# DLRM embedding lookup, pairwise feature products and three-layer top network

A Trainium2 kernel in raw Bass, and a series of changes to it. Each change is traced through the code, then its result is given.

The kernel scores 512 samples in four tiles of 128. Five small tables are looked up on the tensor engine: each is split into three bf16 parts, multiplied by a one-hot matrix into `gram`, and copied by `act` into `cols`, while the other tables' rows are gathered by `pool`, transposed into `turned` and copied to `cols` by `act` and `dve`. For each tile `gram_units` forms the feature products in four units of eight `q` values, and `move_units` on `act` (quadrants 0 and 1) and `dve` (quadrants 2 and 3) copies them into `pairs` for the layers. All order between engines comes from semaphores: `unit_done` and `unit_moved` alternate two places in `gram`, and `found`, `found_copied` and the `ready` counts govern the two-slot lookup buffers.

## The inputs

The reference program's inputs, by name, type and shape:

~~~text
r_dense_features: float32 [512, 128]
ids: int32 [512, 26]
tbl_0: float32 [1000, 128]
tbl_1: float32 [12500, 128]
tbl_2: float32 [1000, 128]
tbl_3: float32 [1000, 128]
tbl_4: float32 [125000, 128]
tbl_5: float32 [1000, 128]
tbl_6: float32 [12500, 128]
tbl_7: float32 [1000, 128]
tbl_8: float32 [12500, 128]
tbl_9: float32 [12500, 128]
tbl_10: float32 [1250, 128]
tbl_11: float32 [1250, 128]
tbl_12: float32 [1250, 128]
tbl_13: float32 [1250, 128]
tbl_14: float32 [12500, 128]
tbl_15: float32 [1250, 128]
tbl_16: float32 [1250, 128]
tbl_17: float32 [1000, 128]
tbl_18: float32 [12500, 128]
tbl_19: float32 [1250, 128]
tbl_20: float32 [1000, 128]
tbl_21: float32 [1250, 128]
tbl_22: float32 [12500, 128]
tbl_23: float32 [1250, 128]
tbl_24: float32 [1000, 128]
tbl_25: float32 [1000, 128]
W_top1: float32 [607, 512]
b_top1: float32 [512]
W_top2: float32 [512, 256]
b_top2: float32 [256]
W_top3: float32 [256, 1]
~~~

## The kernel

This version passes the check below.

~~~python
from contextlib import ExitStack
import concourse.bass as bass
from concourse import mybir
F32 = mybir.dt.float32
BF16 = mybir.dt.bfloat16
F16 = mybir.dt.float16
I32 = mybir.dt.int32
U32 = mybir.dt.uint32
ALU = mybir.AluOpType
ACT = mybir.ActivationFunctionType
P = 128
Q = 32
QUADS = P // Q
SLOTS = 32
GROUP = 4
RESIDENT = 5
PARTS = 3
BANKS = 2
CHUNKS = 7
def dlrm_tower(nc, dense, ids, small_ids, small, tables, w1_dense, w1_pairs, w2, vectors, out):
    B, D = dense.shape
    F = len(small) + 1 + len(tables)
    TILES = B // P
    N1, N2 = w1_dense.shape[2], w2.shape[2]
    C1, C2 = N1 // P, N2 // P
    PITCH = P
    G = QUADS * CHUNKS
    GROUPS = [range(g, min(g + GROUP, F)) for g in range(RESIDENT, F, GROUP)]
    NG = len(GROUPS)
    UNITS = 4
    UQ = Q // UNITS
    LAST = TILES - 1
    V = small[0].shape[0]
    VP = next(p for p in range(P, 0, -1) if V % p == 0)
    VC = V // VP
    assert C1 == 4 and NG - 3 + 1 == C1 and C2 == 2 and D == P and F <= G and QUADS * G <= PITCH and NG == 6 and TILES * P == 512 and V <= 2048
    with ExitStack() as ctx:
        def sb(name, shape, dt=F32):
            return ctx.enter_context(nc.sbuf_tensor(name, shape, dt))
        def ps(name, shape):
            return ctx.enter_context(nc.psum_tensor(name, shape, F32))
        def sem(name):
            return ctx.enter_context(nc.semaphore(name))
        ids_sb = sb("ids_sb", [P, TILES, F - 1], I32)
        dense_sb = sb("dense_sb", [P, TILES, D])
        rows = sb("rows", [P, TILES, len(tables), D])
        cols = sb("cols", [P, TILES, P, SLOTS])
        pairs = sb("pairs", [P, 2, CHUNKS, P])
        identity = sb("identity", [P, P])
        table = sb("table", [VP, RESIDENT, VC, D])
        residue = sb("residue", [VP, VC, D])
        parts = sb("parts", [VP, 2, PARTS, VC, D], BF16)
        onehot = sb("onehot", [VP, 2, VC, TILES * P], BF16)
        ids_wide = sb("ids_wide", [P, 2, TILES * P], I32)
        ids16 = sb("ids16", [P, 2, TILES * P], F16)
        row_index = sb("row_index", [VP, VC], I32)
        row_number = sb("row_number", [VP, VC])
        w1d = sb("w1d", [P, 2, N1])
        w1ds = sb("w1ds", [P, N1])
        w1p = sb("w1p", [P, CHUNKS, N1])
        w2s = sb("w2s", [P, C1, N2])
        vec = sb("vec", [P, C1 + C2 + C2])
        h1 = sb("h1", [P, C1, P])
        h2 = sb("h2", [P, C2, P])
        y = sb("y", [1, B])
        b1, b2, w3 = vec[:, 0:C1], vec[:, C1:C1 + C2], vec[:, C1 + C2:C1 + 2 * C2]
        y_tiles = y[:, :].rearrange("o (q k t) -> o t k q", k=QUADS, t=TILES)
        turned = ps("turned", [P, BANKS, GROUP, P])
        gram = ps("gram", [P, 4 * 512])
        layer_ps = ps("layer_ps", [P, 2, 4 * P])
        found_ps = [gram[:, j * TILES * P:(j + 1) * TILES * P] for j in range(2)]
        h1_ps = [layer_ps[:, n // 2, n % 2 * P:(n % 2 + 1) * P] for n in range(C1)]
        h2_ps = [layer_ps[:, m, 2 * P:3 * P] for m in range(C2)]
        y_ps = layer_ps[0:1, 0, 3 * P:4 * P]
        ids_landed = sem("ids_landed")
        dense_landed = sem("dense_landed")
        table_landed = [sem(f"table_landed{j}") for j in range(RESIDENT)]
        row_index_ready = sem("row_index_ready")
        row_number_ready = sem("row_number_ready")
        wide_landed = [sem(f"wide_landed{j}") for j in range(RESIDENT)]
        ids16_ready = sem("ids16_ready")
        onehot_ready = sem("onehot_ready")
        high_ready = sem("high_ready")
        residue_ready = sem("residue_ready")
        middle_ready = sem("middle_ready")
        low_ready = sem("low_ready")
        found = sem("found")
        found_copied = sem("found_copied")
        gathered = [[sem(f"gathered{t}_{k}") for k in range(NG)] for t in range(TILES)]
        w1d_landed = sem("w1d_landed")
        w1p_landed = sem("w1p_landed")
        w2_landed = sem("w2_landed")
        vec_landed = sem("vec_landed")
        identity_zeroed = sem("identity_zeroed")
        identity_ready = sem("identity_ready")
        cols_zeroed = sem("cols_zeroed")
        w1d_summed = sem("w1d_summed")
        group_turned = [sem(f"group_turned{b}") for b in range(BANKS)]
        group_copied = [sem(f"group_copied{b}") for b in range(BANKS)]
        unit_done = sem("unit_done")
        unit_moved = [sem(f"unit_moved_{e}") for e in ("act", "dve")]
        h1_done = [sem(f"h1_done_{e}") for e in ("act", "dve")]
        h1_relued = [sem(f"h1_relued_{e}") for e in ("act", "dve")]
        h2_done = [sem(f"h2_done_{e}") for e in ("act", "dve")]
        h2_relued = [sem(f"h2_relued_{e}") for e in ("act", "dve")]
        y_done = sem("y_done")
        y_copied = sem("y_copied")
        y_stored = sem("y_stored")
        def bank(t, k):
            return (t * NG + k) % BANKS
        def uses(t, k, b):
            return (t * NG + k + BANKS - 1 - b) // BANKS
        def beside_lookup(j):
            k = 2 * (j - (RESIDENT - NG // 2))
            return range(k, k + 2) if k >= 0 else range(0)
        def beside_stage(k):
            return {NG - 2: range(0), NG - 1: range(0), NG: range(NG - 2, NG)}.get(k, range(k, k + 1))
        block = ctx.enter_context(nc.Block())
        @block.sync
        def _(sp):
            sp.dma_start(ids_sb[:], ids.rearrange("(p t) f -> p t f", t=TILES)).then_inc(ids_landed, 16)
            for j in range(RESIDENT):
                if j >= 2:
                    sp.wait_ge(ids16_ready, j - 1)
                sp.dma_start(ids_wide[:, j % 2], small_ids[j:j + 1, :].to_broadcast([P, TILES * P])).then_inc(wide_landed[j], 16)
                rows_of = small[j].rearrange("(p c) d -> p c d", c=VC)
                for p0, p1 in ((0, VP // 16 * 16), (VP // 16 * 16, VP)):
                    sp.dma_start(table[p0:p1, j], rows_of[p0:p1]).then_inc(table_landed[j], 16)
            sp.dma_start(dense_sb[:], dense.rearrange("(p t) d -> p t d", t=TILES)).then_inc(dense_landed, 16)
            sp.wait_ge(found, 1)
            sp.dma_start(w1d[:], w1_dense).then_inc(w1d_landed, 16)
            sp.dma_start(vec[:], vectors).then_inc(vec_landed, 16)
            sp.dma_start(w1p[:], w1_pairs).then_inc(w1p_landed, 16)
            sp.dma_start(w2s[:], w2).then_inc(w2_landed, 16)
            sp.wait_ge(y_copied, TILES)
            sp.dma_start(out.rearrange("b o -> o b"), y[:]).then_inc(y_stored, 16)
            sp.wait_ge(y_stored, 16)
        @block.gpsimd
        def _(pool):
            pool.memset(identity[:], 0.0).then_inc(identity_zeroed, 1)
            pool.wait_ge(identity_zeroed, 1)
            pool.affine_select(out=identity[:], in_=identity[:], compare_op=ALU.not_equal, fill=1.0, base=0,
                               pattern=[[-1, P]], channel_multiplier=1).then_inc(identity_ready, 1)
            pool.iota(row_index[:], pattern=[[1, VC]], base=0, channel_multiplier=VC).then_inc(row_index_ready, 1)
            pool.wait_ge(ids_landed, 16)
            for t in range(TILES):
                for k in range(NG):
                    for f in GROUPS[k]:
                        n = f - RESIDENT - 1
                        if n >= 0:
                            pool.indirect_dma_start(
                                rows[:, t, n, :], None, tables[n], bass.IndirectOffsetOnAxis(
                                    ap=ids_sb[:, t, f - 1:f].bitcast(U32), axis=0)
                            ).then_inc(gathered[t][k], 16)
        @block.tensor
        def _(pe):
            def transposes(t, k):
                b = bank(t, k)
                if t == 0 and k == 0:
                    pe.wait_ge(dense_landed, 16)
                pe.wait_ge(gathered[t][k], 16 * (len(GROUPS[k]) - (k == 0)))
                if uses(t, k, b) > 0:
                    pe.wait_ge(group_copied[b], uses(t, k, b))
                for n, f in enumerate(GROUPS[k]):
                    row = dense_sb[:, t, :] if f == RESIDENT else rows[:, t, f - RESIDENT - 1, :]
                    last = pe.transpose(turned[:, b, n, :], row, identity[:])
                last.then_inc(group_turned[b], 1)
            def look_up(j):
                if j >= 2:
                    pe.wait_ge(found_copied, j - 1)
                for part, ready in enumerate((high_ready, middle_ready, low_ready)):
                    pe.wait_ge(ready, j + 1)
                    for c in range(VC):
                        if part == 0:
                            pe.wait_ge(onehot_ready, VC * j + c + 1)
                        last = pe.matmul(found_ps[j % 2], parts[:, j % 2, part, c, :], onehot[:, j % 2, c, :],
                                         start=(part == 0 and c == 0), stop=(part == PARTS - 1 and c == VC - 1))
                last.then_inc(found, 1)
            def wait_for_cols(t, groups):
                for b in range(BANKS):
                    pe.wait_ge(group_copied[b], uses(t, groups, b))
            def gram_units(t, u0, u1):
                for u in range(u0, u1):
                    if UNITS * t + u >= 2:
                        for moved in unit_moved:
                            pe.wait_ge(moved, UNITS * t + u - 1)
                    for q in range(u * UQ, (u + 1) * UQ):
                        at = u % 2 * 512 + q % UQ * G
                        for k in range(QUADS):
                            one = cols[:, t, QUADS * q + k, :]
                            last = pe.matmul(gram[Q * k:Q * (k + 1), at:at + G], one, one[:, 0:G], start=True, stop=True)
                    last.then_inc(unit_done, 1)
            def layer1(n, weights, rhs, start=False, stop=False):
                return pe.matmul(h1_ps[n], weights[:, n * P:(n + 1) * P], rhs,
                                 start=start and n % 2 == 0, stop=stop, skip_group_check=True)
            def layer1_dense(t):
                pe.wait_ge(w1d_summed, 1)
                if t > 0:
                    pe.wait_ge(y_copied, t)
                for n in range(C1):
                    layer1(n, w1ds, cols[:, t, :, RESIDENT].rearrange("d (q k) -> d k q", k=QUADS), start=True)
            def layer1_pairs(t, n):
                pe.wait_ge(w1p_landed, 16)
                for c in range(CHUNKS):
                    last = layer1(n, w1p[:, c, :], pairs[:, t % 2, c, :], stop=(c == CHUNKS - 1))
                if n % 2 == 1:
                    last.then_inc(h1_done[n // 2], 1)
            def layer2(t):
                pe.wait_ge(w2_landed, 16)
                for m in range(C2):
                    for n in range(C1):
                        if m == 0 and n % 2 == 0:
                            pe.wait_ge(h1_relued[n // 2], t + 1)
                        last = pe.matmul(h2_ps[m], w2s[:, n, m * P:(m + 1) * P], h1[:, n, :],
                                         start=(n == 0), stop=(n == C1 - 1))
                    last.then_inc(h2_done[m], 1)
            def layer3(t):
                pe.wait_ge(vec_landed, 16)
                for m in range(C2):
                    pe.wait_ge(h2_relued[m], t + 1)
                    last = pe.matmul(y_ps, w3[:, m:m + 1], h2[:, m, :], start=(m == 0), stop=(m == C2 - 1))
                last.then_inc(y_done, 1)
            def stage(s, k):
                if k == 0:
                    if s == 0:
                        pe.wait_ge(cols_zeroed, 1)
                        pe.wait_ge(found_copied, RESIDENT)
                    if s > 0:
                        layer2(s - 1)
                    wait_for_cols(s, NG)
                    gram_units(s, 0, 1)
                    if s > 0:
                        layer3(s - 1)
                    gram_units(s, 1, 2)
                if k == 1:
                    gram_units(s, 2, 4)
                if k == 2:
                    layer1_dense(s)
                if k == 3:
                    for moved in unit_moved:
                        pe.wait_ge(moved, UNITS * (s + 1))
                if k >= 3:
                    layer1_pairs(s, k - 3)
            pe.wait_ge(identity_ready, 1)
            for j in range(RESIDENT):
                for k in beside_lookup(j):
                    transposes(0, k)
                look_up(j)
            for s in range(TILES):
                for k in range(NG + 1):
                    stage(s, k)
                    if s + 1 < TILES:
                        for g in beside_stage(k):
                            transposes(s + 1, g)
            layer2(TILES - 1)
            layer3(TILES - 1)
        def copy_group(eng, copy, t, k):
            b = bank(t, k)
            eng.wait_ge(group_turned[b], uses(t, k, b) + 1)
            f0, n = GROUPS[k][0], len(GROUPS[k])
            copy(cols[:, t, :, f0:f0 + n].rearrange("d b f -> d f b"),
                 turned[:, b, 0:n, :]).then_inc(group_copied[b], 1)
        def move_units(eng, copy, t, e, u0, u1):
            for u in range(u0, u1):
                eng.wait_ge(unit_done, UNITS * t + u + 1)
                unit = gram[:, u % 2 * 512:u % 2 * 512 + UQ * G].rearrange("f (q n) -> f q n", n=G)
                for quad in (2 * e, 2 * e + 1):
                    for j in range(QUADS):
                        g = CHUNKS * j
                        last = copy(pairs[Q * j:Q * (j + 1), t % 2, :, Q * quad + u * UQ:Q * quad + (u + 1) * UQ],
                                    unit[Q * quad:Q * (quad + 1), :, g:g + CHUNKS].rearrange("f q c -> f c q"))
                last.then_inc(unit_moved[e], 1)
        @block.scalar
        def _(act):
            def relu_h1(t):
                act.wait_ge(vec_landed, 16)
                act.wait_ge(h1_done[0], t + 1)
                for n in range(2):
                    last = act.activation(h1[:, n, :], h1_ps[n], ACT.Relu, bias=b1[:, n:n + 1])
                last.then_inc(h1_relued[0], 1)
            def relu_h2(t):
                act.wait_ge(h2_done[0], t + 1)
                act.activation(h2[:, 0, :], h2_ps[0], ACT.Relu, bias=b2[:, 0:1]).then_inc(h2_relued[0], 1)
            def convert_ids(j):
                act.wait_ge(wide_landed[j], 16)
                if j >= 2:
                    act.wait_ge(onehot_ready, VC * (j - 1))
                act.copy(ids16[:, j % 2, :], ids_wide[:, j % 2, :]).then_inc(ids16_ready, 1)
            def split_table(j):
                act.wait_ge(table_landed[j], 32)
                if j >= 2:
                    act.wait_ge(found, j - 1)
                act.copy(parts[:, j % 2, 0], table[:, j]).then_inc(high_ready, 1)
                act.wait_ge(residue_ready, j + 1)
                act.copy(parts[:, j % 2, 1], residue[:]).then_inc(middle_ready, 1)
            def copy_found(j):
                act.wait_ge(found, j + 1)
                act.copy(cols[:, :, :, j].rearrange("d t b -> d (t b)"), found_ps[j % 2]).then_inc(found_copied, 1)
            def stage(s, k):
                if k == 0:
                    if s > 0:
                        relu_h2(s - 1)
                    move_units(act, act.copy, s, 0, 0, 2)
                if k == 1:
                    move_units(act, act.copy, s, 0, 2, 4)
                if k == 4:
                    relu_h1(s)
            convert_ids(0)
            split_table(0)
            convert_ids(1)
            for j in range(RESIDENT):
                for k in beside_lookup(j):
                    if bank(0, k) == 0:
                        copy_group(act, act.copy, 0, k)
                if j + 1 < RESIDENT:
                    split_table(j + 1)
                copy_found(j)
                if j + 2 < RESIDENT:
                    convert_ids(j + 2)
            for s in range(TILES):
                for k in range(NG + 1):
                    stage(s, k)
                    for g in beside_stage(k):
                        if s + 1 < TILES and bank(s + 1, g) == 0:
                            copy_group(act, act.copy, s + 1, g)
            relu_h2(TILES - 1)
        @block.vector
        def _(dve):
            def relu_h1(t):
                dve.wait_ge(vec_landed, 16)
                dve.wait_ge(h1_done[1], t + 1)
                for n in range(2, C1):
                    last = dve.tensor_scalar(h1[:, n, :], h1_ps[n], b1[:, n:n + 1], 0.0, ALU.add, ALU.max)
                last.then_inc(h1_relued[1], 1)
            def relu_h2(t):
                dve.wait_ge(h2_done[1], t + 1)
                dve.tensor_scalar(h2[:, 1, :], h2_ps[1], b2[:, 1:2], 0.0, ALU.add, ALU.max).then_inc(h2_relued[1], 1)
            def copy_y(t):
                dve.wait_ge(y_done, t + 1)
                dve.tensor_copy(y_tiles[:, t, :, :],
                                y_ps.rearrange("o (k q) -> o k q", k=QUADS)).then_inc(y_copied, 1)
            def one_hot(j):
                dve.wait_ge(ids16_ready, j + 1)
                if j >= 2:
                    dve.wait_ge(found, j - 1)
                for c in range(VC):
                    dve.tensor_scalar(onehot[:, j % 2, c, :], ids16[0:VP, j % 2, :], row_number[:, c:c + 1],
                                      None, ALU.is_equal).then_inc(onehot_ready, 1)
            def prepare(j):
                if j == 0:
                    one_hot(j)
                else:
                    dve.wait_ge(low_ready, j)
                dve.wait_ge(high_ready, j + 1)
                dve.tensor_tensor(residue[:], table[:, j], parts[:, j % 2, 0], ALU.subtract).then_inc(residue_ready, 1)
                if j > 0:
                    one_hot(j)
                dve.wait_ge(middle_ready, j + 1)
                dve.tensor_tensor(parts[:, j % 2, 2], residue[:], parts[:, j % 2, 1],
                                  ALU.subtract).then_inc(low_ready, 1)
            def stage(s, k):
                if k == 0:
                    if s > 0:
                        relu_h2(s - 1)
                    move_units(dve, dve.tensor_copy, s, 1, 0, 1)
                    if s > 0:
                        copy_y(s - 1)
                    move_units(dve, dve.tensor_copy, s, 1, 1, 2)
                if k == 1:
                    move_units(dve, dve.tensor_copy, s, 1, 2, 4)
                if k == 6:
                    relu_h1(s)
            dve.memset(cols[:, 0, :, F:SLOTS], 0.0)
            dve.memset(cols[:, 1, :, F:SLOTS], 0.0)
            dve.wait_ge(row_index_ready, 1)
            dve.tensor_copy(row_number[:], row_index[:]).then_inc(row_number_ready, 1)
            dve.wait_ge(row_number_ready, 1)
            prepare(0)
            for j in range(RESIDENT):
                for k in beside_lookup(j):
                    if bank(0, k) == 1:
                        copy_group(dve, dve.tensor_copy, 0, k)
                if j + 1 < RESIDENT:
                    prepare(j + 1)
            for t in range(2, TILES):
                last = dve.memset(cols[:, t, :, F:SLOTS], 0.0)
            last.then_inc(cols_zeroed, 1)
            dve.wait_ge(w1d_landed, 16)
            dve.tensor_tensor(w1ds[:], w1d[:, 0, :], w1d[:, 1, :], ALU.add).then_inc(w1d_summed, 1)
            for s in range(TILES):
                for k in range(NG + 1):
                    stage(s, k)
                    for g in beside_stage(k):
                        if s + 1 < TILES and bank(s + 1, g) == 1:
                            copy_group(dve, dve.tensor_copy, s + 1, g)
            relu_h2(TILES - 1)
            copy_y(TILES - 1)
def kernel(**inputs):
    import numpy as np
    import concourse.bacc as bacc
    from concourse.bass_utils import run_bass_kernel_spmd
    a = {k: np.ascontiguousarray(v) for k, v in inputs.items()}
    dense, ids = a["r_dense_features"], a["ids"]
    tables = [a[f"tbl_{n}"] for n in range(ids.shape[1])]
    w1, w2, w3 = a["W_top1"], a["W_top2"], a["W_top3"]
    D, F, N1 = dense.shape[1], len(tables) + 1, w1.shape[1]
    small_rows = min(len(t) for t in tables)
    small = [n for n, t in enumerate(tables) if len(t) == small_rows][:RESIDENT]
    order = small + [n for n in range(len(tables)) if n not in small]
    slot = {n: s + (s >= len(small)) for s, n in enumerate(order)}
    slot_of = [len(small)] + [slot[n] for n in range(len(tables))]
    w1_dense = np.ascontiguousarray(np.stack([w1[:D], w1[-D:]], axis=1))
    w1_pairs = np.zeros((P, CHUNKS, N1), w1.dtype)
    row = D
    for f in range(F):
        for g in range(f + 1, F):
            first, second = sorted((slot_of[f], slot_of[g]))
            w1_pairs[SLOTS * (second // CHUNKS) + first, second % CHUNKS] = w1[row]
            row += 1
    arrays = {
        "dense": dense, "ids": ids[:, order],
        "small_ids": ids[:, small].reshape(P, -1, len(small)).transpose(2, 1, 0).reshape(len(small), -1),
        **{f"table{s}": tables[n] for s, n in enumerate(order)},
        "w1_dense": w1_dense, "w1_pairs": w1_pairs,
        "w2": np.ascontiguousarray(w2.reshape(N1 // P, P, -1).transpose(1, 0, 2)),
        "vectors": np.concatenate([v.reshape(-1, P).T for v in (a["b_top1"], a["b_top2"], w3)], axis=1),
    }
    nc = bacc.Bacc("TRN2", target_bir_lowering=False, num_devices=1)
    ap = {k: nc.dram_tensor(k, v.shape, mybir.dt.from_np(v.dtype), kind="ExternalInput").ap()
          for k, v in arrays.items()}
    out = nc.dram_tensor("out", (dense.shape[0], 1), F32, kind="ExternalOutput").ap()
    dlrm_tower(nc, ap["dense"], ap["ids"], ap["small_ids"], [ap[f"table{s}"] for s in range(len(small))],
               [ap[f"table{s}"] for s in range(len(small), len(order))],
               ap["w1_dense"], ap["w1_pairs"], ap["w2"], ap["vectors"], out)
    arrays = {k: np.ascontiguousarray(v) for k, v in arrays.items()}
    return run_bass_kernel_spmd(nc, [arrays], core_ids=[0]).results[0]["out"]
~~~

## The check

Each version is built for the chip and then run in the instruction-level simulator with its race detector on. The run must end, and the outputs must be finite and agree with the reference within bounds. A version can fail by a data race (a PSUM bank conflict among them), a semaphore race, a deadlock, NaN or inf, wrong values, a read of memory that it has not written, or a refusal by the build. The simulator fills memory that was never written with NaN and refuses most reads of bytes that still belong to an earlier tile.

## Change 1, to the kernel above

~~~diff
--- before.py
+++ after.py
@@ -185,7 +185,7 @@
                         for moved in unit_moved:
                             pe.wait_ge(moved, UNITS * t + u - 1)
                     for q in range(u * UQ, (u + 1) * UQ):
-                        at = u % 2 * 512 + q % UQ * G
+                        at = q % (2 * UQ) * G
                         for k in range(QUADS):
                             one = cols[:, t, QUADS * q + k, :]
                             last = pe.matmul(gram[Q * k:Q * (k + 1), at:at + G], one, one[:, 0:G], start=True, stop=True)
~~~

The change makes `gram_units` place the block of each `q` at `q % (2 * UQ) * G`, so that two consecutive units lie end to end in `gram`, while `move_units` keeps its view. Two things are to be checked: whether the columns `move_units` reads for a unit are those `gram_units` wrote for it, and whether `pe` writes one unit in a different PSUM bank from the unit being copied.

`q` runs from `8 * u` to `8 * u + 7`, and `at` is now `q % 16 * 28`. Even units fill columns 0 to 223 and odd units fill columns 224 to 447. The view in `move_units` starts at `u % 2 * 512`, so it matches for even units. For odd units it takes columns 512 to 735, where only lookup results from `found_ps[1]` lie, and those would be wrong values.

A bank holds 512 fp32 columns, so columns 0 to 447 all lie in the first bank of `gram`. When `unit_done` reaches 1, `dve` copies quadrant 2 of unit 0 from `gram[64:96]`. `pe` goes straight on to unit 1, because `UNITS * t + u >= 2` is false for 1, and its `k = 2` matmuls write `gram[64:96]` in the same bank. `unit_done` at 1 covers unit 0's matmuls only. The Trainium skill's page "PSUM — Partial Sum Buffer" rules out two engines on one bank and quadrant at once, even at disjoint columns. This race arises on unit 0's copies, before any odd unit is read.

Verdict: it fails with a data race.

Result: the version failed with a data race.

~~~text
PsumBankConflict: PSUM bank conflict (core 0): DVE READ(gram) and the earlier PE WRITE(gram) both use PSUM bank 2, partitions 64-95, and nothing orders them: the earlier instruction is PE instruction #197 and engine DVE is only synchronized with PE instructions through #174. Two engines may not access one 2048-byte PSUM bank within the same 32-partition quadrant at the same time, reads included and whether or not their bytes overlap (here partitions 64-95 on PE and 64-95 on DVE): the bank is one single-ported RAM per partition and the hardware does not arbitrate. On trn2 the NEFF runs to completion and NRT reports TRAINIUM_NC_ERROR_TYPE_PSUM_COLLISION (NRT_EXEC_COMPLETED_WITH_ERR, code 1004), a colliding read can return corrupted data and a colliding Activation or DVE write is mostly dropped; measured for every pairing of a PE write, an Activation read or write and a DVE read or write in one block, clean across quadrants and across banks. Order the two with a semaphore wait, or put them on different banks. (neuron-cc's scheduler fences such pairs, in a pass concourse does not run; Tile serializes the accesses to each PSUM bank.)
[cut]
~~~

## Change 2, to the kernel above

~~~diff
--- before.py
+++ after.py
@@ -66,7 +66,7 @@
         b1, b2, w3 = vec[:, 0:C1], vec[:, C1:C1 + C2], vec[:, C1 + C2:C1 + 2 * C2]
         y_tiles = y[:, :].rearrange("o (q k t) -> o t k q", k=QUADS, t=TILES)
         turned = ps("turned", [P, BANKS, GROUP, P])
-        gram = ps("gram", [P, 4 * 512])
+        gram = ps("gram", [P, 2 * UQ * PITCH])
         layer_ps = ps("layer_ps", [P, 2, 4 * P])
         found_ps = [gram[:, j * TILES * P:(j + 1) * TILES * P] for j in range(2)]
         h1_ps = [layer_ps[:, n // 2, n % 2 * P:(n % 2 + 1) * P] for n in range(C1)]
@@ -185,10 +185,10 @@
                         for moved in unit_moved:
                             pe.wait_ge(moved, UNITS * t + u - 1)
                     for q in range(u * UQ, (u + 1) * UQ):
-                        at = u % 2 * 512 + q % UQ * G
-                        for k in range(QUADS):
-                            one = cols[:, t, QUADS * q + k, :]
-                            last = pe.matmul(gram[Q * k:Q * (k + 1), at:at + G], one, one[:, 0:G], start=True, stop=True)
+                        four = cols[:, t, QUADS * q:QUADS * (q + 1), :]
+                        at = q % (2 * UQ) * PITCH
+                        last = pe.matmul(gram[:, at:at + QUADS * G], four.rearrange("d k f -> d (k f)"),
+                                         four[:, :, 0:G], start=True, stop=True)
                     last.then_inc(unit_done, 1)
             def layer1(n, weights, rhs, start=False, stop=False):
                 return pe.matmul(h1_ps[n], weights[:, n * P:(n + 1) * P], rhs,
@@ -263,10 +263,10 @@
         def move_units(eng, copy, t, e, u0, u1):
             for u in range(u0, u1):
                 eng.wait_ge(unit_done, UNITS * t + u + 1)
-                unit = gram[:, u % 2 * 512:u % 2 * 512 + UQ * G].rearrange("f (q n) -> f q n", n=G)
+                unit = gram[:, u % 2 * UQ * PITCH:(u % 2 + 1) * UQ * PITCH].rearrange("f (q n) -> f q n", n=PITCH)
                 for quad in (2 * e, 2 * e + 1):
                     for j in range(QUADS):
-                        g = CHUNKS * j
+                        g = quad * G + CHUNKS * j
                         last = copy(pairs[Q * j:Q * (j + 1), t % 2, :, Q * quad + u * UQ:Q * quad + (u + 1) * UQ],
                                     unit[Q * quad:Q * (quad + 1), :, g:g + CHUNKS].rearrange("f q c -> f c q"))
                 last.then_inc(unit_moved[e], 1)
~~~

The change replaces the four matmuls per `q` in `gram_units` with one over all four columns, and lays `gram` out at a pitch of `PITCH`. Two things are to be checked: whether `move_units` takes each quadrant's diagonal block from the columns where the wide matmul writes it, and whether the two units in flight occupy separate PSUM banks, with no matmul output crossing a bank.

The stationary operand `four.rearrange("d k f -> d (k f)")` gives output rows `32 * k + f`. The moving operand `four[:, :, 0:G]` gives 112 output columns, 28 for each of the four. Quadrant `k` against itself therefore lies in rows from `32 * k` and columns `at + 28 * k` to `at + 28 * k + 27`. `move_units` reads rows from `Q * quad` and columns from `quad * G + CHUNKS * j`, seven at a time for `j` 0 to 3, which are those 28. For `q = 8 * u + i`, `at` is `u % 2 * 1024 + 128 * i`, and the view has the same start and pitch.

`gram` keeps 2048 columns, four banks of 512. Even units take the first two banks and odd units the last two. Outputs start at multiples of 128 and are 112 wide, so none crosses a bank. Unit `u` waits for both `unit_moved` counts through unit `u - 2`, the last user of its half; the first two units follow the wait for `found_copied` at `RESIDENT`. `start=True` clears written bits, not data (the Trainium skill, "PSUM — Partial Sum Buffer"), so neighbouring blocks in a bank survive.

Verdict: it passes the check.

Result: the version passed the check.

## Change 3, to the kernel above

~~~diff
--- before.py
+++ after.py
@@ -66,7 +66,7 @@
         b1, b2, w3 = vec[:, 0:C1], vec[:, C1:C1 + C2], vec[:, C1 + C2:C1 + 2 * C2]
         y_tiles = y[:, :].rearrange("o (q k t) -> o t k q", k=QUADS, t=TILES)
         turned = ps("turned", [P, BANKS, GROUP, P])
-        gram = ps("gram", [P, 4 * 512])
+        gram = ps("gram", [P, 2 * UQ * PITCH])
         layer_ps = ps("layer_ps", [P, 2, 4 * P])
         found_ps = [gram[:, j * TILES * P:(j + 1) * TILES * P] for j in range(2)]
         h1_ps = [layer_ps[:, n // 2, n % 2 * P:(n % 2 + 1) * P] for n in range(C1)]
@@ -263,7 +263,7 @@
         def move_units(eng, copy, t, e, u0, u1):
             for u in range(u0, u1):
                 eng.wait_ge(unit_done, UNITS * t + u + 1)
-                unit = gram[:, u % 2 * 512:u % 2 * 512 + UQ * G].rearrange("f (q n) -> f q n", n=G)
+                unit = gram[:, u % 2 * UQ * G:(u % 2 + 1) * UQ * G].rearrange("f (q n) -> f q n", n=G)
                 for quad in (2 * e, 2 * e + 1):
                     for j in range(QUADS):
                         g = CHUNKS * j
~~~

The change writes the width of `gram` as `2 * UQ * PITCH` and starts the view in `move_units` at `u % 2 * UQ * G`, while `gram_units` keeps its placement. Two things are to be checked: whether that view starts where `gram_units` writes the unit for both values of `u % 2`, and whether its bank is apart from the one `pe` writes meanwhile.

`2 * UQ * PITCH` is 2048, the width `gram` had. `gram_units` writes even units at columns 0 to 223 and odd units at 512 to 735. The new view starts at `u % 2 * 224`. For even units that is column 0, which matches. For odd units it is columns 224 to 447, where no unit is written and lookup results from `found_ps[0]` remain, so odd units would move wrong values.

A bank holds 512 fp32 columns, so the odd view lies in the first bank, the one that even units are written to. When `unit_done` reaches 2, `act` begins copying unit 1 and reads rows 0 to 31 of that bank for quadrant 0. `pe` enters unit 2 once both `unit_moved` counts reach `4 * 0 + 2 - 1`, which is 1, and the copies of unit 0 alone supply that. Its first matmul, `k = 0`, writes `gram[0:32, 0:28]`, the same bank and quadrant. No wait puts `act`'s copies of unit 1 before it. This race occurs during the run, while the wrong values would appear only when outputs are compared.

Verdict: it fails with a data race.

Result: the version failed with a data race.

~~~text
PsumBankConflict: PSUM bank conflict (core 0): PE WRITE(gram) and the earlier Activation READ(gram) both use PSUM bank 2, partitions 0-31, and nothing orders them: the earlier instruction is Activation instruction #35 and engine PE is only synchronized with Activation instructions through #31. Two engines may not access one 2048-byte PSUM bank within the same 32-partition quadrant at the same time, reads included and whether or not their bytes overlap (here partitions 0-31 on Activation and 0-31 on PE): the bank is one single-ported RAM per partition and the hardware does not arbitrate. On trn2 the NEFF runs to completion and NRT reports TRAINIUM_NC_ERROR_TYPE_PSUM_COLLISION (NRT_EXEC_COMPLETED_WITH_ERR, code 1004), a colliding read can return corrupted data and a colliding Activation or DVE write is mostly dropped; measured for every pairing of a PE write, an Activation read or write and a DVE read or write in one block, clean across quadrants and across banks. Order the two with a semaphore wait, or put them on different banks. (neuron-cc's scheduler fences such pairs, in a pass concourse does not run; Tile serializes the accesses to each PSUM bank.)
[cut]
~~~
